# A change to a kernel

A Trainium2 kernel in Tile. Each change is traced through the code before it is run; then its result is given, and at the end why.

## The inputs

The reference program's inputs, by name, type and shape:

~~~text
x: float32 [4, 56, 56, 96]
L0_conv_norm_w: float32 [96]
L0_conv_norm_b: float32 [96]
L0_conv_in_w: float32 [384, 96]
L0_conv_out_w: float32 [96, 192]
L0_conv_ssm_dtw: float32 [4, 192, 12]
L0_conv_ssm_dtb: float32 [4, 192]
L0_conv_ssm_xw: float32 [4, 44, 192]
L0_conv_ssm_Alog: float32 [4, 192, 16]
L0_conv_ssm_D: float32 [4, 192]
L0_conv_dir_w: float32 [4]
L0_conv_norm2_w: float32 [96]
L0_conv_norm2_b: float32 [96]
L0_conv_ffn_w1: float32 [384, 96]
L0_conv_ffn_b1: float32 [384]
L0_conv_ffn_w2: float32 [96, 384]
L0_conv_ffn_b2: float32 [96]
L1_conv_dw_w: float32 [96, 1, 3, 3]
L1_conv_dw_b: float32 [96]
L1_conv_bn1_g: float32 [96]
L1_conv_bn1_b: float32 [96]
L1_conv_bn1_m: float32 [96]
L1_conv_bn1_v: float32 [96]
L1_conv_pw_w: float32 [96, 96]
L1_conv_pw_b: float32 [96]
L1_conv_bn2_g: float32 [96]
L1_conv_bn2_b: float32 [96]
L1_conv_bn2_m: float32 [96]
L1_conv_bn2_v: float32 [96]
L1_conv_ln_g: float32 [96]
L1_conv_ln_b: float32 [96]
L1_conv_in_proj_w: float32 [384, 96]
L1_conv_conv_w: float32 [192, 1, 3, 3]
L1_conv_conv_b: float32 [192]
L1_conv_x_proj_w: float32 [4, 38, 192]
L1_conv_dt_w: float32 [4, 192, 6]
L1_conv_dt_b: float32 [4, 192]
L1_conv_A_logs: float32 [768, 16]
L1_conv_Ds: float32 [768]
L1_conv_out_norm_g: float32 [192]
L1_conv_out_norm_b: float32 [192]
L1_conv_out_proj_w: float32 [96, 192]
L1_conv_fus_w: float32 [96, 192]
L1_conv_fus_b: float32 [96]
L1_conv_fus_ln_g: float32 [96]
L1_conv_fus_ln_b: float32 [96]
L2_attn_Wqkv: float32 [96, 288]
L2_attn_bqkv: float32 [288]
L2_attn_Wff: float32 [96, 96]
L2_attn_bff: float32 [96]
L2_ffn_W1: float32 [384, 96]
L2_ffn_b1: float32 [384]
L2_ffn_W2: float32 [96, 384]
L2_ffn_b2: float32 [96]
L3_attn_Wqkv: float32 [96, 288]
L3_attn_bqkv: float32 [288]
L3_attn_Wff: float32 [96, 96]
L3_attn_bff: float32 [96]
L3_ffn_W1: float32 [384, 96]
L3_ffn_b1: float32 [384]
L3_ffn_W2: float32 [96, 384]
L3_ffn_b2: float32 [96]
~~~

## The kernel

This version passes the check below. Parts that the changes do not touch are left out, as marked.

~~~python
from contextlib import ExitStack
from itertools import chain, cycle
import numpy as np
import concourse.bass as bass
import concourse.tile as tile
from concourse import mybir
from concourse._compat import with_exitstack
from concourse.masks import make_identity
F32 = mybir.dt.float32
F16 = mybir.dt.float16
BF16 = mybir.dt.bfloat16
F8 = mybir.dt.float8e5
AF = mybir.ActivationFunctionType
ALU = mybir.AluOpType
AX = mybir.AxisListType
NB = 4
HS = 56
L = HS * HS
C = 96
DI = 192
NS = 16
NE = 2
NG = 3
NQ = 4
NT = 112
CW = 448
CR = CW // HS
NCW = L // CW
CS = 448
ROW = CS + 2
WIDE = NG * ROW + 2
INNER = slice(2, CS + 2)
NCS = L // CS
RANK = (12, 6)
NW, LATE_NW = 13, 20
NWIN = 5
OWN = ()
OWN_TAIL = ()
SPARE = (0.9, 2.4)
ACT_LIMIT, PE_LIMIT = 4.0, 7.0
BANKS, LATE_BANKS = 2, 4
DEPTH, LATE_DEPTH = 3, 6
WARM, PER_P = 6.8, 1.6
ORDER = (((0, 0), (0, 1), (1, 0), (1, 1)), ((0, 1), (1, 0), (1, 1), (0, 0)))
WD = NE * 128 + NE * C + NE + NE * NQ * NG
EXP_AND_LN = 6
class Cols:
    def __init__(self, rows):
        self.rows, self.parts, self.at, self.n = rows, [], {}, 0
    def add(self, name, a):
        a = np.asarray(a)
        a = a.reshape(a.shape[0], -1)
        if a.shape[0] < self.rows:
            a = np.concatenate([a, np.zeros((self.rows - a.shape[0], a.shape[1]), a.dtype)], 0)
        self.at[name] = (self.n, a.shape[1])
        self.parts.append(a)
        self.n += a.shape[1]
    def array(self):
        return np.ascontiguousarray(np.concatenate(self.parts, 1))
def _in_blocks(w):
    u, z = w[..., :DI], w[..., DI:]
    return np.concatenate([u[..., :128], z[..., :128], u[..., 128:], z[..., 128:]], -1)
def lay_out(i):
    i = {k: np.asarray(v) for k, v in i.items()}
    c96, c128, w96, w128, q96, q128 = Cols(C), Cols(128), Cols(C), Cols(128), Cols(C), Cols(128)
    p0, p1 = "L0_conv_", "L1_conv_"
    for n in ("norm_w", "norm_b", "norm2_w", "norm2_b", "ffn_b2"):
        c96.add("0" + n, i[p0 + n][:, None])
    for n in (
        "dw_b bn1_g bn1_b bn1_m bn1_v pw_b bn2_g bn2_b bn2_m bn2_v ln_g ln_b fus_b fus_ln_g fus_ln_b"
    ).split():
        c96.add("1" + n, i[p1 + n][:, None])
    by_row = lambda w: w.reshape(-1, 32, 3, 3).transpose(2, 1, 0, 3).reshape(C, -1)
    c96.add("1conv_w", by_row(np.concatenate([np.reshape(i[p1 + n], (-1, 9)) for n in ("conv_w", "dw_w")])))
    for l in "23":
        c96.add(l + "bq", i[f"L{l}_attn_bqkv"][:C, None])
# ... lines 77 to 79 left out
    scan = (
        (i[p0 + "ssm_xw"], i[p0 + "ssm_dtw"], i[p0 + "ssm_dtb"], i[p0 + "ssm_Alog"], i[p0 + "ssm_D"]),
        (
            i[p1 + "x_proj_w"],
            i[p1 + "dt_w"],
            i[p1 + "dt_b"],
            i[p1 + "A_logs"].reshape(4, DI, NS),
            i[p1 + "Ds"].reshape(4, DI),
        ),
    )
    wd = np.zeros((2, 4, 128, WD), np.float32)
    for l, (xw, dw, db, al, dd) in enumerate(scan):
        r = RANK[l]
        for k in range(4):
# ... lines 94 to 100 left out
            wt[32 : 32 + r] = dw[k].T
            bias = np.zeros((128, NE), np.float32)
            bias[:C] = db[k].reshape(NE, C).T
            a = al[k].reshape(NE, NG, 32, 4, NQ).transpose(2, 3, 0, 4, 1).reshape(128, -1)
            wd[l, k] = np.concatenate([m.reshape(128, -1), wt, bias, a], 1)
        c128.add(f"{l}D", dd.T.reshape(NE, C, 4).swapaxes(0, 1))
    c128.add("0dir", np.broadcast_to(i[p0 + "dir_w"], (128, 4)))
    c128.add("0b1", i[p0 + "ffn_b1"].reshape(3, 128).T)
    for n, v in (
        ("1conv_b", i[p1 + "conv_b"][:, None]),
        ("1g", i[p1 + "out_norm_g"][:, None]),
        ("1b", i[p1 + "out_norm_b"][:, None]),
    ):
        c128.add(n + "a", v[:128])
        c128.add(n + "b", v[128:])
    w96.add("0in", _in_blocks(i[p0 + "in_w"].T))
    w96.add("1in", _in_blocks(i[p1 + "in_proj_w"].T))
    w96.add("0w1", i[p0 + "ffn_w1"].T)
    w96.add("1pw", i[p1 + "pw_w"])
    f = i[p1 + "fus_w"].T
    w96.add("1fa", f[:C])
    w96.add("1fb", f[C:])
    w96.add("1out", i[p1 + "out_proj_w"])
    w = i[p0 + "out_w"].T
    w128.add("0outa", w[:128])
# ... lines 126 to 137 left out
class Net:
    def __init__(self, ctx, tc, aps, at, out):
        self.tc, self.nc, self.aps, self.at, self.out = tc, tc.nc, aps, at, out
        pool = lambda name, **kw: ctx.enter_context(tc.tile_pool(name=name, **kw))
        self.const = pool("const", bufs=1)
# ... lines 143 to 145 left out
        self.nw, self.nwin, self.depth, self.banks, self.ring = NW, NWIN, DEPTH, BANKS, None
        self.tables = False
        self.both = self.big.tile([C, NE, L], F32, name="U")
        self.U = [self.both[:, e] for e in range(NE)]
        self.Y = [self.big.tile([C, L], F32, name=f"Y{e}") for e in range(NE)]
        self.wp = pool("work", bufs=2)
        self.setup()
        self.dg = None
# ... lines 154 to 159 left out
        d = lambda name, *shape: [self.dram.tile(list(shape), F32, name=f"{name}{i}") for i in range(NB)]
# ... lines 161 to 164 left out
    def open_scans(self):
        self.scan_pool = ExitStack()
        self.sp = self.scan_pool.enter_context(self.tc.tile_pool(name="scan", bufs=2))
    def late(self):
        self.scan_pool.close()
        self.wp = self.pool("late", bufs=2)
        self.nw, self.nwin, self.depth, self.banks = LATE_NW, LATE_DEPTH + 1, LATE_DEPTH, LATE_BANKS
        tags = (("ps", BANKS), ("da0", 1), ("da1", 1), ("da2", 1), ("pp", 1), ("b", 1), ("y", 1))
        self.ring = cycle([t for t in tags for _ in range(t[1])])
    def ps(self):
        tag, bufs = next(self.ring) if self.ring else ("ps", BANKS)
        return self.psum.tile([128, 512], F32, tag=tag, name=tag, bufs=bufs)
    def w(self, rows=128):
        return self.wp.tile([128, CW], F32, tag="w", name="w", bufs=self.nw)[:rows]
    def par(self, group, name):
        a, n = self.at[group][name]
        return self.tiles[group][:, a : a + n]
    def fold(self, name, w, g=None):
        nc = self.nc
        n = w.shape[1]
        o = self.const.tile([C, n], F32, name=name)
        if g is not None:
            nc.vector.tensor_scalar_mul(o, w, g)
            w = o
        ps = self.ps()
        nc.tensor.matmul(ps[:C, :n], self.avg96, w, start=True, stop=True)
        nc.vector.tensor_tensor(o, w, ps[:C, :n], ALU.subtract)
        return o
    def fold_bias(self, name, w, b, extra=None):
        nc = self.nc
        o = self.const.tile([128, 3], F32, name=name)
        ps = self.ps()
        for m in range(3):
            nc.tensor.matmul(ps[:, m : m + 1], w[:, 128 * m : 128 * m + 128], b, start=True, stop=True)
        if extra is None:
            nc.vector.tensor_copy(o, ps[:, :3])
        else:
            nc.vector.tensor_tensor(o, ps[:, :3], extra, ALU.add)
        return o
    def small(self, name, rows, cols, *terms):
        nc = self.nc
        o = self.const.tile([rows, cols], F32, name=name)
        ps = self.ps()
        for i, (a, b) in enumerate(terms):
            nc.tensor.matmul(ps[:rows, :cols], a, b, start=i == 0, stop=i == len(terms) - 1)
        nc.vector.tensor_copy(o, ps[:rows, :cols])
        return o
    def setup(self):
        nc, tc, const = self.nc, self.tc, self.const
        par = self.par
        self.tiles = {}
        for g in ("c96", "c128", "w128"):
            t = const.tile(list(self.aps[g].shape), F32, name=g)
            nc.scalar.dma_start(t, self.aps[g])
            self.tiles[g] = t
        self.qkv = const.tile([C + 1, 2, 3 * C], F32, name="qkv")
        for n in range(2):
            nc.scalar.dma_start(self.qkv[C : C + 1, n, :], self.aps["bqkv"][n : n + 1, :])
        self.ident = const.tile([128, 128], F32, name="ident")
        make_identity(nc, self.ident)
        self.four = const.tile([128, 32], F32, name="four")
        nc.vector.tensor_reduce(self.four, self.ident.rearrange("p (d s) -> p d s", s=4), AX.X, ALU.add)
        self.three = const.tile([C, 32], F32, name="three")
        nc.vector.tensor_reduce(self.three, self.ident[:C, :C].rearrange("p (y d) -> p d y", y=3), AX.X, ALU.add)
        self.avg96 = const.tile([C, C], F32, name="avg96")
        nc.vector.memset(self.avg96, 1.0 / C)
        self.cen96 = const.tile([C, C], F32, name="cen96")
        nc.vector.tensor_tensor(self.cen96, self.ident[:C, :C], self.avg96, ALU.subtract)
        self.avg192 = const.tile([128, C], F32, name="avg192")
        nc.vector.memset(self.avg192, 1.0 / DI)
        self.neg192 = const.tile([128, 128], F32, name="neg192")
        nc.vector.memset(self.neg192, -1.0 / DI)
        self.cen192 = const.tile([128, 128], F32, name="cen192")
        nc.vector.tensor_tensor(self.cen192, self.ident, self.neg192, ALU.add)
        self.power = const.tile([128, 4], F32, name="power")
        nc.vector.memset(self.power, -0.5)
        self.eps = {}
        for e in (1e-5, 1e-6):
            self.eps[e] = const.tile([128, 1], F32, name=f"eps{int(1e6 * e + 0.5)}")
            nc.vector.memset(self.eps[e], e)
        self.mask = const.tile([C, 6, 16], F32, name="mask")
        nc.gpsimd.memset(self.mask, 16.0**-0.5)
        nc.gpsimd.affine_select(
            out=self.mask, in_=self.mask, compare_op=ALU.is_ge, fill=0.0, base=0,
            pattern=[[-16, 6], [0, 16]], channel_multiplier=1,
        )
        nc.gpsimd.affine_select(
            out=self.mask, in_=self.mask, compare_op=ALU.is_ge, fill=0.0, base=15,
            pattern=[[16, 6], [0, 16]], channel_multiplier=-1,
        )
    def fold_weights(self):
        nc, tc, const = self.nc, self.tc, self.const
        par = self.par
        w = const.tile([128, 4], F32, name="wts")
        m = const.tile([128, 1], F32, name="wmax")
        d = par("c128", "0dir")
        nc.vector.tensor_reduce(m, d, AX.X, ALU.max)
        nc.vector.tensor_scalar(w, d, m, None, ALU.subtract)
        nc.scalar.activation(w, w, AF.Exp)
        nc.vector.tensor_reduce(m, w, AX.X, ALU.add)
        nc.vector.reciprocal(m, m)
        nc.vector.tensor_scalar(w, w, m, None, ALU.mult)
        self.cscale = const.tile([128, 4], F32, name="cscale")
        nc.vector.tensor_reduce(m, self.ident[:, : 2 * NS : 2], AX.X, ALU.add)
        nc.vector.tensor_scalar(self.cscale, w, m, None, ALU.mult)
        nc.vector.tensor_scalar(m, m, -1.0, 1.0, ALU.mult, ALU.add)
        nc.vector.tensor_scalar(self.cscale, self.cscale, m, None, ALU.add)
        self.skip = []
        for l in range(2):
            dv = par("c128", f"{l}D")[:C].rearrange("p (e k) -> p e k", e=NE)
            s = const.tile([C, NE], F32, name=f"dsum{l}")
            if l == 0:
                dw = const.tile([C, NE, 4], F32, name="dw")
                nc.vector.tensor_tensor(dw, dv, w[:C].unsqueeze(1).to_broadcast([C, NE, 4]), ALU.mult)
                dv = dw
            nc.vector.tensor_reduce(s, dv, AX.X, ALU.add)
            g = const.tile([C, NE, C], F32, name=f"skip{l}")
            for e in range(NE):
                nc.vector.tensor_scalar_mul(g[:, e], self.ident[:C, :C], s[:, e : e + 1])
            self.skip.append(g)
        bn = {}
        for n, bias in (("bn1", "1dw_b"), ("bn2", "1pw_b")):
            s = const.tile([C, 1], F32, name=n + "s")
            t = const.tile([C, 1], F32, name=n + "t")
            nc.scalar.activation(s, par("c96", f"1{n}_v"), AF.Sqrt, bias=self.eps[1e-5][:C])
            nc.vector.reciprocal(s, s)
            nc.vector.tensor_tensor(s, s, par("c96", f"1{n}_g"), ALU.mult)
            nc.vector.tensor_tensor(t, par("c96", bias), par("c96", f"1{n}_m"), ALU.subtract)
            nc.vector.tensor_tensor(t, t, s, ALU.mult)
            nc.vector.tensor_tensor(t, t, par("c96", f"1{n}_b"), ALU.add)
            bn[n] = (s, t)
        self.bn1 = bn["bn1"]
        self.w1q = const.tile([C, 2, 3, 128], F8, name="w1q")
        self.w2q = const.tile([128, 2, 3, C], F8, name="w2q")
        self.b1q = const.tile([128, 2, 3], F32, name="b1q")
        self.b2q = const.tile([C, 2], F32, name="b2q")
        with tc.tile_pool(name="stage", bufs=1) as st:
            self.sel = const.tile([128, NQ, 128], BF16, name="sel")
            parts = st.tile([128, 128], F32, name="parts")
            nc.vector.tensor_tensor(parts[:, :32], self.ident[:, 64:96], self.ident[:, 96:], ALU.add)
            nc.vector.tensor_tensor(parts[:, :32], parts[:, :32], self.ident[:, :32], ALU.add)
            for q in range(NQ):
                nc.vector.tensor_copy(
                    self.sel[:, q].rearrange("p (d s) -> p d s", s=4),
                    parts[:, 8 * q + 1 : 8 * q + 8 : 2].unsqueeze(1).to_broadcast([128, 32, 4]),
                )
            self.some = self.upper(self.tiles["w128"][:, :CS])
            self.minus = const.tile([128, 64], BF16, name="minus")
            nc.vector.tensor_scalar(self.minus[64:], self.ident[64:, 64:], -1.0, None, ALU.mult)
            self.zeros = const.tile([128, 2 * HS], BF16, name="zeros")
            nc.vector.memset(self.zeros, 0.0)
            t = st.tile([C, 2, 3, 128], F32, name="q96")
            nc.scalar.dma_start(t.rearrange("p l m f -> p (l m f)"), self.aps["q96"])
            nc.vector.tensor_copy(self.w1q, t, saturate=False)
            t = st.tile([128, 2, 3, C], F32, name="q128")
            nc.scalar.dma_start(t.rearrange("p l m f -> p (l m f)"), self.aps["q128"])
            nc.vector.tensor_copy(self.w2q, t, saturate=False)
            for n, l in enumerate("23"):
                t = st.tile([128, 3], F8, name="b1s")
                nc.vector.tensor_copy(t, par("c128", l + "b1"), saturate=False)
                nc.vector.tensor_copy(self.b1q[:, n, :], t)
                t = st.tile([C, 1], F8, name="b2s")
                nc.vector.tensor_copy(t, par("c96", l + "b2"), saturate=False)
                nc.vector.tensor_copy(self.b2q[:, n : n + 1], t)
            t = st.tile(list(self.aps["w96"].shape), F32, name="w96")
# ... lines 330 to 342 left out
            self.wff = const.tile([C, 2, C], F32, name="wff")
            self.wqt = const.tile([C, 2, C], F32, name="wqt")
            for n, l in enumerate("23"):
                f = st.tile([C, 3 * C], F32, name="qkvf")
                w = par("w96", l + "qkv")
                ps = self.ps()
                nc.tensor.matmul(ps[:C, : 3 * C], self.avg96, w, start=True, stop=True)
                nc.vector.tensor_tensor(self.qkv[:C, n], w, ps[:C, : 3 * C], ALU.subtract)
                ps = self.ps()
                nc.tensor.transpose(ps[:C, :C], self.qkv[:C, n, :C], self.ident[:C, :C])
                nc.vector.tensor_copy(self.wqt[:, n], ps[:C, :C])
                nc.vector.tensor_copy(self.wff[:, n], par("w96", l + "ff"))
            s2, t2 = bn["bn2"]
            t = st.tile([C, C], F32, name="pws")
# ... lines 357 to 362 left out
            for n, s in (("a", slice(0, 128)), ("b", slice(128, DI))):
                rows = s.stop - s.start
                y = self.small("wy" + n, rows, C, (out[:, s], par("w96", "1fb")))
                for l, p in ((self.wyg, "1g"), (self.wyb, "1b")):
                    t = const.tile([rows, C], F32, name="w" + p + n)
                    nc.vector.tensor_scalar_mul(t, y, par("c128", p + n)[:rows])
                    l.append(t)
    def in_order(self, a, orient, lo, n):
        a = a.rearrange("p (h w) -> p w h" if orient else "p (h w) -> p h w", w=HS)
        return a[:, lo // HS : (lo + n) // HS, :]
    def pp(self):
        return self.psum.tile([128, 512], F32, tag="pp", name="pp", bufs=1)[:, :CS]
    def project_step(self, ch, e):
        if e == 0:
            ch.ps = self.pp()
        self.nc.tensor.matmul(
            ch.ps.rearrange("p (a b) -> p a b", b=HS), ch.par.wx[:, e],
            self.in_order(self.U[e], ch.orient, ch.c * CS, CS), start=e == 0, stop=e == NE - 1,
        )
    def parameters(self, ch):
        nc, sp = self.nc, self.sp
        if ch.step == 0:
            self.p = p = Step()
            wd = sp.tile([128, WD], F32, name="wd")
# ... lines 387 to 393 left out
            p.na = sp.tile([128, NE, NQ, NG], F32, name="na")
            p.carry = sp.tile([128, NE, NQ, NG], F32, name="carry")
        ch.par = self.p
    def inputs(self, ch):
        if ch.opening:
            assert ch.c in self.loaded
        elif ch.first:
            assert (ch.l, ch.i) in self.ready
        for n in [ch.c] if ch.opening else range(NCS)[:: -1 if ch.rev else 1] if ch.first else ():
            a = slice(n * CS, (n + 1) * CS)
            for e in range(NE):
                self.nc.sync.dma_start(self.U[e][:, a], self.ud[ch.i][C * e : C * e + C, a])
    def rows(self, ch):
        nc, sp, p = self.nc, self.sp, ch.par
        if ch.step == 0:
            na = p.na.rearrange("p e q g -> p (e q g)")
            nc.scalar.activation(na, p.alog, AF.Exp)
            nc.scalar.mul(na, na, -1.0)
        ch.cf = sp.tile([128, CS], F32, name="cf", bufs=3)
        if ch.l == 0:
            nc.scalar.activation(ch.cf, ch.ps, AF.Copy, scale=self.cscale[:, ch.k : ch.k + 1])
        else:
            nc.scalar.copy(ch.cf, ch.ps)
    def step_size(self, ch, e):
        rows = slice(32, 32 + RANK[ch.l])
        ch.pd = self.pp()[:C]
        self.nc.tensor.matmul(ch.pd, ch.par.wt[rows, C * e : C * e + C], ch.cf[rows], start=True, stop=True)
    def softplus(self, ch, e):
        scalar = self.nc.scalar
        if e == 0:
            ch.dtc = self.shifted(C, NE, "dtc", 1)
        scalar.activation(ch.dtc[:, e], ch.pd, AF.Exp, bias=ch.par.dtb[:, e : e + 1])
        if e == NE - 1:
            scalar.activation(ch.dtc, ch.dtc, AF.Ln, bias=1.0)
    def shifted(self, rows, n, name, bufs=2):
        t = self.sp.tile([rows, 2 + n * CS], F32, name=name, bufs=bufs)
        return t[:, 2:].rearrange("p (n t) -> p n t", t=CS)
    def times_u(self, ch):
        ch.duc = self.sp.tile([C, NE, CS], F32, name="duc", bufs=1)
        u = self.both.rearrange("p e (h w) -> p e w h" if ch.orient else "p e (h w) -> p e h w", w=HS)
        lo = ch.c * CS // HS
        in_rows = lambda t: t.rearrange("p e (a b) -> p e a b", b=HS)
        self.nc.gpsimd.tensor_tensor(in_rows(ch.duc), in_rows(ch.dtc), u[:, :, lo : lo + CS // HS], ALU.mult)
    def park(self, t):
        d = self.dram.tile([NE, 32, NG, CS], F32, tag="dd", name="dd", bufs=6)
        for g in range(NG):
            self.nc.sync.dma_start(d[:, :, g].rearrange("e d t -> d e t"), t[32 * g : 32 * g + 32])
        return d
    def spread(self, t, d):
        rows = d.rearrange("d g t -> d (g t)").unsqueeze(1).to_broadcast([32, 4, NG * CS])
        self.nc.sync.dma_start(t.rearrange("p g t -> p (g t)"), rows)
    def spread_dt(self, ch, e):
        ch.dt.append(self.sp.tile([128, NG, CS], F32, name="dt"))
        self.spread(ch.dt[e], ch.dtd[e])
    def spread_du(self, ch, e):
        ch.du.append(self.shifted(128, NG, "du"))
        self.spread(ch.du[e], ch.dud[e])
    def groups(self, t, at):
        return t[:, at : at + NG * ROW].rearrange("p (g t) -> p g t", t=ROW)
    def fetch(self, ch, q):
        t = self.sp.tile([128, 2, CS], F32, name="cb", bufs=5)
        rows = ch.cd[8 * q : 8 * q + 8].rearrange("(s k) t -> s (k t)", k=2)
        self.nc.sync.dma_start(
            t.rearrange("p k t -> p (k t)"), rows.unsqueeze(0).to_broadcast([32, 4, 2 * CS])
        )
        ch.cb.append(t)
    def prepare(self, ch, o):
        nc = self.nc
        if o == -14:
            self.parameters(ch)
        if o == (-14 if ch.opening else -12):
            self.inputs(ch)
        if o == -9:
            ch.cd = self.dram.tile([2 * NS, CS], F32, tag="cd", name="cd", bufs=3)
# ... lines 468 to 481 left out
    def prepare_on_scalar(self, ch, o):
        if o == -10:
            self.rows(ch)
        elif o in (-9, -8):
            part = slice(64 if o == -9 else 96, 128)
            self.nc.scalar.copy(ch.cf[part], ch.ps[part])
        elif o in (-7, -6):
            self.softplus(ch, o + 7)
    def on_tensor(self, ch, o):
        for e in self.projected(ch, o):
            self.project_step(ch, e)
        if o in (-10, -9):
            self.less(ch, 64 if o == -10 else 96)
        elif o in (-8, -7):
            self.step_size(ch, o + 8)
    def projected(self, ch, o):
        return () if o not in (-12, -11) else (o + 12,) if not ch.first else (0, 1) if o == -11 else ()
    def less(self, ch, at):
        self.nc.tensor.matmul(
            ch.ps[at:], self.minus[at:, at - 64 :], self.upper(ch.cf[at:]), start=False, stop=True, skip_group_check=True
        )
    def spread_b(self, ch, q):
        ps = self.psum.tile([128, 512], F32, tag="b", name="b", bufs=1)[:, :CS]
        self.nc.tensor.matmul(ps, self.sel[:, q], self.upper(ch.cf), start=True, stop=True)
        return ps
    def upper(self, x):
        return x.bitcast(BF16).rearrange("p (t h) -> p t h", h=2)[:, :, 1]
    def scans(self):
        nc, sp = self.nc, self.sp
        chunks = []
        for l in range(2):
            for i in range(NB):
                for n, (orient, rev) in enumerate(ORDER[l]):
                    for step in range(NCS):
                        ch = Step()
                        ch.l, ch.i, ch.orient, ch.rev, ch.step = l, i, orient, rev, step
                        ch.k = 2 * orient + rev if l == 0 else orient + 2 * rev
                        ch.c = NCS - 1 - step if rev else step
                        ch.n, ch.first = n, n == 0 and step == 0
                        ch.skip = n == 0
# ... lines 522 to 526 left out
        per = NE * NQ
        da = [self.psum.tile([128, 512], F32, name=f"da{g}")[:, : CS + 4] for g in range(NG)]
        for t in da:
            nc.vector.memset(t, 0.0)
        def steps(n):
            return [(ch, n - per * j) for j, ch in enumerate(chunks[max(0, n // per) : n // per + 3], max(0, n // per))]
        def ahead(n):
            for ch, o in steps(n):
                self.on_tensor(ch, o)
# ... lines 536 to 545 left out
        def decay(n, g):
            if n < len(rounds):
                ch, e, q = rounds[n]
                nc.scalar.activation(da[g][:, INNER], ch.dt[e][:, g], AF.Exp, scale=ch.par.na[:, e, q, g : g + 1])
        def column(t, at):
            return t[:, at : at + 2 * ROW + 1 : ROW]
        def carried(n):
            if n < len(rounds):
                ch, e, q = rounds[n]
                hs[n] = sp.tile([128, WIDE], F32, name="h", bufs=3)
                if not ch.step:
                    return
                nc.scalar.copy(column(hs[n], ROW if ch.rev else 1), ch.par.carry[:, e, q])
        def kept(n):
            ch, e, q = rounds[n]
            if ch.step < NCS - 1:
                nc.scalar.copy(ch.par.carry[:, e, q], column(hs[n], 2 if ch.rev else CS + 1))
        def own(n):
            ch, e, q = rounds[n]
            return NQ * e + q in (OWN_TAIL if ch.l and ch.i else OWN)
        hs, bs = {}, {}
        def tokens(t):
            return self.groups(t, 2)[:, :, :CS]
        def begin(n):
            if n < len(rounds):
                ch, e, q = rounds[n]
                bs[n] = self.spread_b(ch, q)
                if not own(n):
                    nc.gpsimd.tensor_tensor(tokens(hs[n])[:, 2], ch.du[e][:, 2], ch.cb[q][:, 1], ALU.mult)
        def products(n):
            ch, e, q = rounds[n]
            for g in range(3 if own(n) else 2):
                nc.vector.tensor_tensor(tokens(hs[n])[:, g], ch.du[e][:, g], bs[n], ALU.mult)
        def scan(n, g):
            ch, e, q = rounds[n]
            c = 1 if ch.step else 0
            way = slice(CS + 1 + c, 1, -1) if ch.rev else slice(2 - c, CS + 2)
            h = hs[n][:, g * ROW :]
            nc.vector.tensor_tensor_scan(h[:, way], da[g][:, way], h[:, way], 0.0, ALU.mult, ALU.add)
# ... lines 585 to 587 left out
        self.exp_and_ln()
        self.tables = True
        for g in range(NG):
            decay(0, g)
        late = []
        for n, (ch, e, q) in enumerate(rounds):
# ... lines 594 to 602 left out
            for c, o in steps(n):
                self.prepare_on_scalar(c, o)
            ended = late.pop(0) if len(late) == 2 else None
            if ended:
                self.keep_busy(ended[2])
# ... lines 608 to 623 left out
            hc = sp.tile([128, NG, CS], F32, name="hc", bufs=3)
            nc.gpsimd.tensor_tensor(
                hc, tokens(hs[n]), ch.cb[q][:, 0].unsqueeze(1).to_broadcast([128, NG, CS]), ALU.mult,
            )
            late.append((ch, e, q, hc))
# ... lines 629 to 631 left out
        self.keep_sums(ch, e, q)
        yield "C", len(rounds), 0
    def keep_busy(self, q):
        if q:
            self.add_zeros(int(max(0.0, WARM - self.work) + 0.5))
        self.work = 0.0
    def add_zeros(self, n):
        for _ in range(n):
            self.nc.tensor.matmul(self.y[:C], self.zeros[:, :C], self.some, start=False, stop=False)
    def add_up(self, ch, e, q, hc):
        nc = self.nc
        if q == 0:
            self.y = self.psum.tile([128, 512], F32, tag="y", name="y", bufs=1)[:, :CS]
            o = self.y[:C].rearrange("p (a b) -> p a b", b=HS)
            a, w = (self.U[e], self.skip[ch.l][:, e]) if ch.skip else (self.Y[e], self.ident[:C, :C])
            nc.tensor.matmul(o, w, self.in_order(a, ch.orient, ch.c * CS, CS), start=True, stop=False)
            self.add_zeros(2)
        for n, g in enumerate((0, 1, 2, 2)):
            nc.tensor.matmul(
                self.y[32 * n : 32 * n + 32], self.four, hc[:, g], start=n == 3, stop=n == 3 or q == NQ - 1,
            )
    def keep_sums(self, ch, e, q):
        y = self.in_order(self.Y[e], ch.orient, ch.c * CS, CS)
        self.nc.scalar.copy(y, self.y[:C].rearrange("p (a b) -> p a b", b=HS))
        if ch.n < 3:
            return
        s = slice(ch.c * CS, (ch.c + 1) * CS) if ch.orient == 0 else slice(0, L)
        if ch.orient == 0 or ch.last:
            self.nc.sync.dma_start(self.yd[ch.i][C * e : C * e + C, s], self.Y[e][:, s])
        if e == NE - 1:
            self.kept = (ch.l, ch.i, ch.step + 1)
    def factor(self, *x):
        xc = self.ps()[:C, :CW]
        for n, t in enumerate(x):
            self.nc.tensor.matmul(xc, self.cen96, t, start=n == 0, stop=n == len(x) - 1)
        return xc
    def exp_and_ln(self):
        scalar = self.nc.scalar
        scalar.add_instruction(
            mybir.InstLoadActFuncSet(
                name=self.nc.get_next_instruction_name(), engine=mybir.EngineType.Activation, act_func_set_id=EXP_AND_LN
            )
        )
    def squares(self, xc):
        sq = self.w(xc.shape[0])
        self.nc.scalar.activation(sq, xc, AF.Square)
        return sq
    def spread_factor(self, eps, *terms):
        nc = self.nc
        if self.ring:
            ps, f = self.ps()[:C, :CW], terms[0][0][:C]
            for n, (sq, avg) in enumerate(terms):
                nc.tensor.matmul(ps, avg, sq, start=n == 0, stop=n == len(terms) - 1)
            yield "F1 a1.2"
            nc.scalar.activation(f, ps, AF.Ln, bias=self.eps[eps][:C])
            nc.scalar.activation(f, f, AF.Exp, scale=-0.5)
            yield "C0"
            return f
        ps = self.ps()
        blocks = [slice(q * NT, (q + 1) * NT) for q in range(4)]
        for q, b in enumerate(blocks):
            for n, (sq, avg) in enumerate(terms):
                nc.tensor.matmul(ps[:NT, q : q + 1], sq[:, b], avg[:, :1], start=n == 0, stop=n == len(terms) - 1)
        rs = self.wp.tile([NT, 4], F32, name="rs", bufs=12)
        if not self.tables:
            yield "F0 a.3"
            nc.scalar.activation(rs, ps[:NT, :4], AF.Identity, bias=self.eps[eps][:NT])
            nc.gpsimd.tensor_tensor(rs, rs, self.power[:NT], ALU.pow)
            yield "C1 p2.4"
        else:
            yield "F1 a.6"
            nc.scalar.activation(rs, ps[:NT, :4], AF.Ln, bias=self.eps[eps][:NT])
            nc.scalar.activation(rs, rs, AF.Exp, scale=-0.5)
            yield "C1 p2.4"
        ps = self.ps()[:C, :CW]
        for q, b in enumerate(blocks):
            nc.tensor.matmul(
                ps[:, b], rs[:, q : q + 1].to_broadcast([NT, C]), self.ident[:NT, :NT], start=True, stop=True
            )
        return ps
    def normed(self, eps, x, held, out=None):
        xc = self.factor(x)
        yield "F0 a.5"
        sq = self.squares(xc)
        yield "C1 p1"
        f = yield from self.spread_factor(eps, (sq, self.avg96))
        yield f"C{held}"
        out = self.w(C) if out is None else out
        self.nc.vector.tensor_tensor(out, x, f, ALU.mult)
        return out
    def project(self, l, i, xr, s):
        nc = self.nc
        b = self.in_b[l]
        d = (self.ud, self.md)[l][i]
        yield "C2 p2.6"
        ps = []
        for m in (1, 2):
            ps.append(self.ps()[:, :CW])
            nc.tensor.matmul(ps[-1], self.in_w[l][:, 128 * m : 128 * m + 128], xr, start=True, stop=True)
        yield "F1 a3.8"
        t = [self.w(), self.w()]
        nc.scalar.activation(t[0], ps[0], AF.Silu, bias=b[:, 1:2])
        nc.scalar.activation(t[1][64:], ps[1][64:], AF.Silu, bias=b[64:, 2:3])
        self.exp_and_ln()
        yield "F0 a.6"
        nc.scalar.activation(t[1][:64], ps[1][:64], AF.Identity, bias=b[:64, 2:3])
        yield "C1 p1.3"
        p = self.ps()[:, :CW]
        nc.tensor.matmul(p, self.in_w[l][:, :128], xr, start=True, stop=True)
        yield "F0 a.6"
        nc.sync.dma_start(self.zd[i][:128, s], t[0])
        nc.sync.dma_start(self.zd[i][128:, s], t[1][64:])
        nc.sync.dma_start(d[128:, s], t[1][:64])
        t = self.w()
        nc.scalar.activation(t, p, AF.Identity, bias=b[:, 0:1])
        yield "C0"
        nc.sync.dma_start(d[:128, s], t)
    def get(self, d, rows, s):
        t = self.w(rows)
        self.nc.sync.dma_start(t, d[:, s])
        return t
    def diagonals(self, w):
        t = self.wp.tile([C, 3 * NG, 3, 32], F32, name="dg", bufs=1)
        out = []
        for n in range(w.shape[1] // 3):
            for x in range(3):
                self.nc.gpsimd.tensor_scalar_mul(t[:, n, x], self.three, w[:, 3 * n + x : 3 * n + x + 1])
                yield "F0"
            out.append(t[:, n])
        return out
    def conv(self, diag, parts):
        for n, x in enumerate((1, 0, 2)):
            dx = x - 1
            x0, x1 = max(0, -dx), min(HS, HS - dx)
            for block, win, ps, r0, rows in parts:
                o = ps.rearrange("p (a b) -> p a b", b=HS)
                self.nc.tensor.matmul(
                    o[:, :, x0:x1], diag[block][:, x], win[:, r0 : r0 + rows, x0 + dx : x1 + dx],
                    start=n == 0, stop=n == 2,
                )
    def window(self, d, block, c, n=2):
        t = self.wp.tile([C, 2, CR, HS], F32, name="win", bufs=self.nwin)
        rows = d[32 * block : 32 * block + 32 * n].rearrange("(b r) t -> r b t", r=32)
        for y in range(3):
            a = (c * CR + y) * HS
            self.nc.sync.dma_start(
                t[32 * y : 32 * y + 32, :n].rearrange("p b u v -> p b (u v)"), rows[:, :, a : a + CW]
            )
        return t
    def overlap(self, part, n, depth=9, ready=lambda c: True):
        live, c = [], 0
        while live or c < n:
            if self.slot == "C" and c < n and len(self.live) < min(depth, self.depth) and ready(c):
                live.append([part(c), "C0", 0])
                self.live.append(live[-1])
                c += 1
            chosen = []
            for g in live:
# ... lines 790 to 794 left out
                if place[0] == self.slot and held <= self.banks and self.room(act, pe):
                    self.spend(act, pe)
                    g[2] = new
                    chosen.append((act, len(chosen), g))
            for act, n_, g in sorted(chosen):
                g[1] = next(g[0], None)
# ... lines 801 to 804 left out
    def spend(self, act, pe):
        self.work += PER_P * pe
        self.backlog = [a + b for a, b in zip(self.backlog, (act, pe))]
    def half_round(self):
        self.backlog = [max(0.0, a - b) for a, b in zip(self.backlog, SPARE)]
    def room(self, act, pe):
        a, p = self.backlog
        return not self.paced or (act == 0 or a + act <= ACT_LIMIT) and (pe == 0 or p + pe <= PE_LIMIT)
    def load(self, i):
        nc = self.nc
        def part(c):
            s = slice(c * CW, (c + 1) * CW)
            t = self.w(NT)[:, : 4 * C].rearrange("q (t c) -> q t c", t=4)
            nc.sync.dma_start(t, self.aps["x"][i, s].rearrange("(t q) c -> q t c", q=NT))
            yield "C0"
            yield "C1 p2.6"
            ps = self.ps()[:C, :CW]
            for q in range(4):
                nc.tensor.transpose(ps[:, q * NT : (q + 1) * NT], t[:, q, :], self.ident[:NT, :NT])
            yield "F0 a.5"
            x = self.w(C)
            nc.scalar.copy(x, ps)
            yield "C1 p1.3"
            nc.sync.dma_start(self.xd[i][:, s], x)
            xr = yield from self.normed(1e-6, x, 0)
# ... lines 830 to 837 left out
    def middle(self, i):
# ... lines 839 to 845 left out
        def part(c):
            s = slice(c * CW, (c + 1) * CW)
            d, z = self.yd[i], self.zd[i]
            ya, yb, za, zb = self.get(d[:128], 128, s), self.get(d[128:], 64, s), self.get(z[:128], 128, s), self.get(z[128:], 64, s)
            x = self.get(self.xd[i], C, s)
            yield "C0"
            yield "C0"
            nc.gpsimd.tensor_tensor(ya, ya, za, ALU.mult)
            nc.gpsimd.tensor_tensor(yb, yb, zb, ALU.mult)
            yield "C1 p2.6"
            ps = self.ps()[:C, :CW]
            nc.tensor.matmul(ps, par("w128", "0outa"), ya, start=True, stop=False)
            nc.tensor.matmul(ps, par("w128", "0outb")[:64], yb, start=False, stop=True)
            yield "C1 p1.3"
            nc.vector.tensor_tensor(x, x, ps, ALU.add)
            xr = yield from self.normed(1e-6, x, 1)
            g, ps = [], [self.ps()[:, :CW]]
            nc.tensor.matmul(ps[0], self.w1[:, :128], xr, start=True, stop=True)
            yield "F0 a3.2"
            g.append(self.w())
            nc.scalar.activation(g[0], ps[0], AF.Gelu, bias=self.b1[:, :1])
            self.exp_and_ln()
            yield "C2 p2.6"
            for m in (1, 2):
                ps.append(self.ps()[:, :CW])
                nc.tensor.matmul(ps[m], self.w1[:, m * 128 : (m + 1) * 128], xr, start=True, stop=True)
            yield "F0 a3.8"
            for m in (1, 2):
                g.append(self.w())
                nc.scalar.activation(g[m], ps[m], AF.Gelu, bias=self.b1[:, m : m + 1])
            self.exp_and_ln()
            yield "C1 p3.9"
            ps = self.ps()[:C, :CW]
            for m in range(3):
                nc.tensor.matmul(ps, w2[:, m, :], g[m], start=m == 0, stop=m == 2)
            yield "C1 p1.3"
            nc.vector.scalar_tensor_tensor(x, ps, par("c96", "0ffn_b2"), x, ALU.add, ALU.add)
            nc.sync.dma_start(self.xd[i][:, s], x)
# ... lines 884 to 889 left out
        def convolve(c):
            s = slice(c * CW, (c + 1) * CW)
            wins = [self.window(self.mw[i], n, c) for n in (0, 2)]
            yield "C0"
# ... lines 894 to 896 left out
            win = self.window(self.mw[i], 4, c)
            yield "F0 a3.2"
            t = self.w()
            nc.scalar.activation(t, ps, AF.Silu, bias=par("c128", "1conv_ba"))
            self.exp_and_ln()
            yield "C1 p2"
            ps = self.ps()
            o = [ps[64 * h : 64 * h + 64, : CW // 2] for h in range(2)]
# ... lines 905 to 908 left out
            nc.sync.dma_start(self.ud[i][:128, s], t)
            yield "F0 a3.4"
            t = self.w(64)
            for h in range(2):
                nc.scalar.activation(
                    t[:, h * CW // 2 : (h + 1) * CW // 2], o[h], AF.Silu, bias=par("c128", "1conv_bb")[:64]
                )
            self.exp_and_ln()
# ... lines 917 to 920 left out
    def run(self, part):
        got = []
        def whole(_):
            yield "C1"
            got.append((yield from part))
        yield from self.overlap(whole, 1)
        return got[0]
    def branch(self, i):
        nc = self.nc
        def part(c):
            s = slice(c * CW, (c + 1) * CW)
            z = self.zd[i]
            wins = [self.window(self.xw[i], n, c, min(2, NG - n)) for n in (0, 2)]
# ... lines 934 to 938 left out
            self.conv(self.dg, parts)
            yield "F0 a.7"
            fo = self.w(C)
            nc.scalar.activation(fo, ps, AF.Relu, bias=self.bn1[1], scale=self.bn1[0])
            yield "C1 p3.9"
            ps = self.ps()[:C, :CW]
            nc.tensor.matmul(ps, self.wc, fo, start=True, stop=False)
            nc.tensor.matmul(ps, self.wyb[0], za, start=False, stop=False)
            nc.tensor.matmul(ps, self.wyb[1], zb, start=False, stop=True)
            yield "F0 a.6"
            nc.scalar.activation(fo, ps, AF.Identity, bias=self.bf)
            yield "C0"
            nc.sync.dma_start(self.fd[i][:, s], fo)
        yield from self.overlap(part, NCW, 2)
    def fuse(self, i):
        nc = self.nc
        par = self.par
        def part(c):
            s = slice(c * CW, (c + 1) * CW)
            d, z = self.yd[i], self.zd[i]
            za, zb = self.get(z[:128], 128, s), self.get(z[128:], 64, s)
            ya, yb = self.get(d[:128], 128, s), self.get(d[128:], 64, s)
            yield "C0"
            yield "C1 p2.6"
            pa = self.ps()[:, :CW]
            nc.tensor.matmul(pa, self.cen192, ya, start=True, stop=False)
            nc.tensor.matmul(pa, self.neg192[:64], yb, start=False, stop=True)
            yield "F1 a.5"
            sa = self.squares(pa)
            yield "C1 p2.6"
            nc.vector.tensor_tensor(za, za, pa, ALU.mult)
            pb = self.ps()[:64, :CW]
            nc.tensor.matmul(pb, self.neg192[:, :64], ya, start=True, stop=False)
            nc.tensor.matmul(pb, self.cen192[:64, :64], yb, start=False, stop=True)
            yield "F1 a.5"
            nc.scalar.activation(yb, pb, AF.Square)
            yield "C1 p1.5"
            nc.vector.tensor_tensor(zb, zb, pb, ALU.mult)
            fo = self.get(self.fd[i], C, s)
            f = yield from self.spread_factor(1e-5, (sa, self.avg192), (yb, self.avg192[:64]))
            yield "F0 a.5"
            rs = self.w(C)
            nc.scalar.copy(rs, f)
            yield "C1 p2.6"
            ps = self.ps()[:C, :CW]
            nc.tensor.matmul(ps, self.wyg[0], za, start=True, stop=False)
            nc.tensor.matmul(ps, self.wyg[1], zb, start=False, stop=True)
            yield "C1 p2.6"
            nc.vector.tensor_tensor(rs, rs, ps, ALU.mult)
            xc = self.factor(fo, rs)
            yield "F0 a1.1"
            sq = self.squares(xc)
            nc.scalar.activation(fo, xc, AF.Copy, scale=par("c96", "1fus_ln_g"))
            yield "C1 p1"
            f = yield from self.spread_factor(1e-5, (sq, self.avg96))
            yield "C1"
            nc.vector.tensor_tensor(fo, fo, f, ALU.mult)
            x = self.get(self.xd[i], C, s)
            yield "C0"
            nc.gpsimd.tensor_tensor(x, fo, x, ALU.add)
            yield "F0 a.5"
            nc.scalar.activation(x, x, AF.Identity, bias=par("c96", "1fus_ln_b"))
            yield "C1 p1.3"
            nc.sync.dma_start(self.md[i][:C, s], x)
            yield from self.gram(0, i, c, x, s)
        yield from self.overlap(part, NCW, ready=lambda c: self.kept >= (1, i, c + 1))
    def attend(self, i):
        nc = self.nc
        par = self.par
        for n in range(2):
            wq, bq = yield from self.run(self.attention(n, self.g.pop(i)))
            def ffn(c):
                s = slice(c * CW, (c + 1) * CW)
                d = self.md[i][:C]
                x, xr = self.get(d, C, s), self.get(self.xrd[i], C, s)
                yield "C0"
                yield "C1 p1.3"
                ps = self.ps()[:C, :CW]
                nc.tensor.matmul(ps, wq, xr, start=True, stop=True)
                yield "C1 p1.3"
                nc.vector.scalar_tensor_tensor(x, ps, bq, x, ALU.add, ALU.add)
                xc = self.factor(x)
                yield "F0 a1.1"
                sq = self.squares(xc)
                xs = self.w(C)
                nc.scalar.copy(xs, xc)
                yield "C1 p1"
                f = yield from self.spread_factor(1e-5, (sq, self.avg96))
                yield "C1 p.6"
                xq = self.wp.tile([C, CW], F8, name="xq", bufs=self.depth)
                nc.vector.tensor_tensor(xq, xs, f, ALU.mult, saturate=False)
                hq = self.wp.tile([128, 3, CW], F8, name="hq", bufs=self.depth)
                def relu(m, ps):
                    h = self.wp.tile([128, CW], F16, name="h", bufs=2)
                    if m == 1 and self.ring:
                        nc.vector.tensor_copy(h, ps)
                        nc.vector.tensor_scalar(h, h, self.b1q[:, n, m : m + 1], 0.0, ALU.add, ALU.max)
                        nc.vector.tensor_copy(hq[:, m], h, saturate=False)
                        return
                    nc.scalar.copy(h, ps)
                    nc.scalar.activation(h, h, AF.Relu, bias=self.b1q[:, n, m : m + 1])
                    nc.scalar.activation(hq[:, m], h, AF.Copy, saturate=False)
                ps = self.ps()[:, :CW]
                nc.tensor.matmul(ps, self.w1q[:, n, 0, :], xq, start=True, stop=True)
                yield "F0 a1.7"
                relu(0, ps)
                yield "C2 p1.2"
                ps = []
                for m in (1, 2):
                    ps.append(self.ps()[:, :CW])
                    nc.tensor.matmul(ps[-1], self.w1q[:, n, m, :], xq, start=True, stop=True)
                yield "F0 a3.3"
                for m in (1, 2):
                    relu(m, ps[m - 1])
                yield "C1 p1.5"
                ps = self.ps()[:C, :CW]
                for m in range(3):
                    nc.tensor.matmul(ps, self.w2q[:, n, m, :], hq[:, m], start=m == 0, stop=m == 2)
                yield "F0 a1.1"
                y = self.wp.tile([C, CW], F16, name="yq", bufs=self.depth - 1)
# ... lines 1059 to 1079 left out
    def gram(self, n, i, c, x, s):
        nc = self.nc
        xr = self.wp.tile([C + 1, CW], F32, name="xra", bufs=self.depth)
# ... lines 1083 to 1086 left out
        ps = self.ps()
# ... lines 1088 to 1093 left out
        ps = self.ps()[:m, :m]
# ... lines 1095 to 1098 left out
        if c == 0:
            self.g[i] = self.wp.tile([m, m], F32, name="gram", bufs=3)
# ... lines 1101 to 1103 left out
    def attention(self, n, g):
        nc = self.nc
        m = C + 1
        def step(rows, *terms):
            ps = self.ps()[:rows, :C]
            nc.tensor.matmul(ps, *terms, start=True, stop=True)
            o = self.wp.tile([m, C], F32, tag="at", name="at", bufs=2)[:rows]
            return ps, o
        ps, gv = step(m, g, self.qkv[:, n, 2 * C :])
        yield "C1"
        nc.vector.tensor_copy(gv, ps)
        ps, kv = step(C, gv, self.qkv[:, n, C : 2 * C])
        yield "C1"
        nc.vector.tensor_tensor(kv, ps, self.mask.rearrange("p a b -> p (a b)"), ALU.mult)
        ps, p = step(C, kv, self.wff[:, n])
# ... lines 1119 to 1121 left out
        ps = self.ps()[:C, :1]
        nc.tensor.matmul(ps, p, self.par("c96", l + "bq"), start=True, stop=True)
        yield "C1"
        bq = self.wp.tile([C, 1], F32, name="bq", bufs=2)
        nc.vector.tensor_tensor(bq, ps, self.par("c96", l + "bff"), ALU.add)
        ps, _ = step(C, self.wqt[:, n], p)
        yield "C0"
        wq = self.wp.tile([C, C], F32, name="wq", bufs=2)
# ... lines 1130 to 1134 left out
def tile_net(ctx: ExitStack, tc: tile.TileContext, aps, at, out):
    net = Net(ctx, tc, aps, at, out)
    def go_on(lanes):
        return [lane for lane in lanes if next(lane, lane) is not lane]
    def alone(lanes, until=lambda: False):
        net.slot, net.paced = "C", False
        while lanes and not until():
            lanes = go_on(lanes)
            net.slot = "CF"[net.slot == "C"]
        return lanes
# ... lines 1145 to 1153 left out
    E = mybir.EngineType
# ... lines 1155 to 1168 left out
def kernel(**inputs):
# ... lines 1170 to 1172 left out
    data, at = lay_out(inputs)
    nc = _bacc.Bacc("TRN2", target_bir_lowering=False, num_devices=1, dynamic_dma_scratch_size=4096)
    arrays, aps = {}, {}
    for name, a in data.items():
        arrays[f"in_{name}_dram"] = a
        aps[name] = nc.dram_tensor(
            f"in_{name}_dram", a.shape, mybir.dt.from_np(a.dtype), kind="ExternalInput"
        ).ap()
    out = nc.dram_tensor("out_0_dram", (NB, L, C), mybir.dt.from_np(dtype), kind="ExternalOutput").ap()
# ... lines 1182 to 1186 left out
~~~

## The check

Each version is built for the chip and then run in the instruction-level simulator with its race detector on. The run must end, and the outputs must be finite and agree with the reference within bounds. A version can fail by a data race, a semaphore race, a deadlock, NaN or inf, wrong values, a read of memory that it has not written, or a refusal by the build. The simulator fills memory that was never written with NaN and refuses most reads of bytes that still belong to an earlier tile. Tile gives a tile its slot at its first write; tiles of one tag take their slots in the order in which the code first writes them, while other ready work may be reordered; a deadlock over slots is found when the kernel is built.

## Change 1, to the kernel above

~~~diff
--- before.py
+++ after.py
@@ -232,6 +232,9 @@
         nc.vector.tensor_tensor(self.cen96, self.ident[:C, :C], self.avg96, ALU.subtract)
         self.avg192 = const.tile([128, C], F32, name="avg192")
         nc.vector.memset(self.avg192, 1.0 / DI)
+        self.pick = const.tile([128, C], F32, name="pick")
+        nc.vector.tensor_reduce(self.pick[:, :1], self.ident[:, ::32], AX.X, ALU.add)
+        nc.vector.tensor_copy(self.pick[:, 1:], self.pick[:, :1].to_broadcast([128, C - 1]))
         self.neg192 = const.tile([128, 128], F32, name="neg192")
         nc.vector.memset(self.neg192, -1.0 / DI)
         self.cen192 = const.tile([128, 128], F32, name="cen192")
@@ -689,20 +692,30 @@
             return f
         ps = self.ps()
         blocks = [slice(q * NT, (q + 1) * NT) for q in range(4)]
+        if self.tables:
+            for n, (sq, avg) in enumerate(terms):
+                for q, b in enumerate(blocks):
+                    nc.tensor.matmul(
+                        ps[32 * q : 32 * q + 32, :NT], avg[:, :32], sq[:, b], start=n == 0, stop=n == len(terms) - 1
+                    )
+            rs = self.wp.tile([128, NT], F32, name="rsb", bufs=4)
+            yield "F1 a.6"
+            nc.scalar.activation(rs, ps[:, :NT], AF.Ln, bias=self.eps[eps])
+            nc.scalar.activation(rs, rs, AF.Exp, scale=-0.5)
+            yield "C1 p1.4"
+            ps = self.ps()[:C, :CW]
+            for q, b in enumerate(blocks):
+                r = slice(32 * q, 32 * q + 32)
+                nc.tensor.matmul(ps[:, b], self.pick[r], rs[r], start=True, stop=True)
+            return ps
         for q, b in enumerate(blocks):
             for n, (sq, avg) in enumerate(terms):
                 nc.tensor.matmul(ps[:NT, q : q + 1], sq[:, b], avg[:, :1], start=n == 0, stop=n == len(terms) - 1)
-        rs = self.wp.tile([NT, 4], F32, name="rs", bufs=12)
-        if not self.tables:
-            yield "F0 a.3"
-            nc.scalar.activation(rs, ps[:NT, :4], AF.Identity, bias=self.eps[eps][:NT])
-            nc.gpsimd.tensor_tensor(rs, rs, self.power[:NT], ALU.pow)
-            yield "C1 p2.4"
-        else:
-            yield "F1 a.6"
-            nc.scalar.activation(rs, ps[:NT, :4], AF.Ln, bias=self.eps[eps][:NT])
-            nc.scalar.activation(rs, rs, AF.Exp, scale=-0.5)
-            yield "C1 p2.4"
+        rs = self.wp.tile([NT, 4], F32, name="rs", bufs=3)
+        yield "F0 a.3"
+        nc.scalar.activation(rs, ps[:NT, :4], AF.Identity, bias=self.eps[eps][:NT])
+        nc.gpsimd.tensor_tensor(rs, rs, self.power[:NT], ALU.pow)
+        yield "C1 p2.4"
         ps = self.ps()[:C, :CW]
         for q, b in enumerate(blocks):
             nc.tensor.matmul(
~~~

### Trace

1. The hunks in order.
- Hunk 1, `setup`: a new const tile `pick` [128, 96] fp32, 384 bytes a partition, written by one `tensor_reduce` and one `tensor_copy` on VectorE from `ident`.
- Hunk 2a, `spread_factor`: a new branch for `self.tables` true and `self.ring` unset. The means go to `ps[32q:32q+32, :112]` in one "ps" bank. A new tag "rsb" [128, 112] with bufs=4 holds the factor. Four matmuls with `pick[r]` and `rs[r]` write a second "ps" tile.
- Hunk 2b: the old path keeps only the Identity and `pow` form. Tag "rs" goes from bufs=12 to bufs=3.

2. `pick`. `ident[:, ::32]` is columns 0, 32, 64, 96. The sum over them is 1 on partitions 0, 32, 64, 96 and 0 elsewhere. The copy reads column 0 and writes columns 1 to 95, so source and destination do not overlap. All 96 columns are written in `setup`, before any lane calls `spread_factor`.

3. Is the new branch reached? `scans` sets `self.tables = True` after `self.exp_and_ln()`, and `self.ring` stays None until `late()`. `middle` calls `normed`, and `fuse` waits on `self.kept >= (1, i, c + 1)`, which `keep_sums` sets during the scans. The removed `else` branch served exactly this phase. The lane order in `tile_net` is left out, but the printed lines put norms of the scan phase on the new branch.

4. First group of matmuls, one term (`normed`). `avg96[:, :32]` is [96, 32], and `sq[:, b]` is [96, 112] with b = 0:112, 112:224, 224:336, 336:448. The output for q = 0..3 is partitions 0-31, 32-63, 64-95, 96-127, columns 0:112. Each of the 32 partitions gets the mean square of token 112q + j. Both operands start at partition 0, so all four share one row tile and differ by column tile. `add_up` already writes `self.y[32 * n : 32 * n + 32]` with the same placement of outputs by quadrant, and step 5 checks the flags separately.

5. Two terms (`fuse`): `(sa, avg192)` with K = 128, and `(yb, avg192[:64])` with K = 64. The order is n=0 with q = 0..3 and start=True, then n=1 with q = 0..3 and start=False. Does the start at q=1 clear the bits of q=0? The Trainium skill, "PSUM — Partial Sum Buffer", states that a first matmul clears the bank only on the quadrants it writes, and that groups in different quadrants of one bank are independent. Each q owns one quadrant, so the n=1 matmul adds onto its own partial sum. Both terms start at row 0, so this group does not mix row positions. Whether the builder accepts four interleaved open groups in one tile, the Trainium skill does not say.

6. `rs` in "rsb". `ps[:, :NT]` covers 128 partitions by 112 columns, all written in step 4, so nothing unwritten is read. `self.eps[eps]` is [128, 1] and matches the partition count. The argument of Ln is a mean of squares plus eps and is positive. Exp with scale -0.5 gives the inverse root, which is finite. The tile is written after "F1" and last read after the next "C1". At most depth 3 parts hold one, for a single half-round each, against 4 slots. Space is 4 × 448 = 1792 bytes, less 9 small "rs" slots. The total cannot be formed because pool lines are left out.

7. Second group, values. `pick[r]` is [32, 96] with only its first row equal to 1. `rs[r]` is [32, 112]. The output `ps[:, b]` is [96, 112], with out[m, j] = rs[32q, j], the factor for token 112q + j. All 448 columns are written, and start=True on each only clears bits, since nothing accumulates. The arithmetic agrees with the old path.

8. Second group, placement. The operands start at SBUF partitions 0, 32, 64, 96 for q = 0..3. The Trainium skill, "TensorE: Matmul & The Clock Gate", states that the row tile follows the operands' start partition, that 0, 32, 64 and 96 are legal, and that K=32 matmuls in distinct row groups run concurrently, starting about 4 ns apart. The four outputs are columns 0:112, 112:224, 224:336 and 336:448 fp32, which is bytes 0 to 1792 of a single 2 KiB bank. All four write partitions 0-95, so quadrants 0, 1 and 2 are shared.

9. Does anything separate these four writes? They are consecutive instructions in `for q, b in enumerate(blocks)`, with no other engine between them and no wait. Their column ranges are disjoint, so no data dependency joins them, and Tile gives two TensorE instructions queue order only. Queue order fixes start and end order but allows overlap. The Trainium skill, "PSUM — Partial Sum Buffer", states that different row tiles cannot access one bank at the same time, that software must synchronise them, and that such writes of one tiling mode into one bank × quadrant raise the collision error. The old path used `rs[:, q : q + 1].to_broadcast([NT, C])` with `ident[:NT, :NT]`, all from partition 0, which is one row tile. The change introduces four row tiles writing one bank with nothing ordering them. This is a bank conflict on every call of the new branch.

10. Comparison with mixed rows in the passing code. `less` uses rows from 64 or 96, but it reads `ch.cf`, which ScalarE copies out of `ch.ps` between those matmuls, so semaphores separate them. `step_size` takes a fresh `self.pp()` tile each time. Neither case excuses step 9.

11. Tag "rs" at bufs=3. It is now used only on the path chosen before `self.tables` is set. Each tile is written after "F0" and read after the following "C1", and `overlap` admits at most `self.depth` = 3 live parts through `len(self.live) < min(depth, self.depth)`. Three slots cover three parts, and the readers are written in the code before a fourth writer, so no slot cycle forms. The removed `else` block had no explicit waits. The cost "p2.4" becoming "p1.4" alters pacing only.

12. Weighing. Values, shapes and initialisation close in steps 2 to 7, and the slot counts close in steps 6 and 11. The fault in steps 8 and 9 is structural and does not depend on the schedule: four K=32 matmuls from row tiles 0, 32, 64 and 96 write one PSUM bank on shared quadrants with queue order alone. A build refusal over SBUF space is possible but rests on unseen lines and ranks below. The forecast is a PSUM bank conflict at the first norm of the scan phase.

Verdict before the run: it fails with a data race (chance of passing: 17 in 100).

### Result

The version failed with a data race.

~~~text
PsumBankConflict: PSUM bank conflict (core 0): PE WRITE(ps_836) and the earlier PE WRITE(ps_836) both use PSUM bank 0, partitions 0-31, and nothing orders them: the earlier instruction is PE instruction #204 and engine PE is only synchronized with PE instructions through #184. PSUM collision: two Tensor Engine matmuls from different row tiles (stationary operands at SBUF partitions 0 and 32, tiling mode 32x128) write the same PSUM bank quadrant (partitions 0-95 and 0-95) without ordering. The PE array runs different row tiles of one tiling mode concurrently; on trn2 this is NRT error 1004 (PSUM_COLLISION) at 4 or more fp32 columns per matmul and silently wrong sums at 1-2 columns.
Prior Instruction I-837 :  PE Matmult out=[dt.float32@ps_836_set:[[512, 96], [1, 112]]] in=[dt.float32@rsb_799_set:[[112, 32], [1, 112]], dt.float32@pick_96_set:[[96, 32], [1, 96]]] start_tensor_calc=True stop_tensor_calc=True tile_size=(32, 128) tile_position=(0, 0) 
Current Instruction I-838 :  PE Matmult out=[dt.float32@ps_836_set+112:[[512, 96], [1, 112]]] in=[dt.float32@rsb_799_set+3584:[[112, 32], [1, 112]], dt.float32@pick_96_set+3072:[[96, 32], [1, 96]]] start_tensor_calc=True stop_tensor_calc=True tile_size=(32, 128) tile_position=(32, 0) 
~~~

## Trying a fix

Steps 8 and 9 found this: I-837 and I-838 write ps_836 in bank 0 from row tiles (0, 0) and (32, 0), because `pick[r]` and `rs[r]` start at partitions 0 and 32. All four selections need one row tile, with a stationary operand that singles out row 32q.

~~~diff
--- before.py
+++ after.py
@@ -706,6 +706,6 @@
             ps = self.ps()[:C, :CW]
             for q, b in enumerate(blocks):
-                r = slice(32 * q, 32 * q + 32)
-                nc.tensor.matmul(ps[:, b], self.pick[r], rs[r], start=True, stop=True)
+                row = self.ident[:, 32 * q : 32 * q + 1].to_broadcast([128, C])
+                nc.tensor.matmul(ps[:, b], row, rs, start=True, stop=True)
             return ps
         for q, b in enumerate(blocks):
~~~

Column 32q of `ident`, broadcast to 96 columns, contracts all 128 written, finite rows of `rs` and returns row 32q exactly as intended. All four matmuls start at partition 0 and use one row tile, so queue order suffices. The old path already broadcast a stationary column. `pick` stays allocated but loses its reader, and no space is added. The remaining risk is the two-term group in `fuse`, whose four interleaved quadrants the run may not have reached. Chance of passing: 82 in 100.

The patched version passed the check.

The run confirms that one row tile removes the conflict and that the four-quadrant groups which the run reached pass the simulator. That the two-term group of `fuse` runs on this branch rests on the left-out lane order. The patched version was not run on a chip. The patch cures the fault by changing the operands and adds no wait. One row tile is not the only cure, as the try's "need one row tile" suggests: a wait between the matmuls, or a PSUM bank for each row tile, would also keep them apart. `pick` has no printed reader left, so its lines in `setup` could go.

## Why change 1 failed

Different row tiles must not access one PSUM bank at once, and software has to synchronise them. The rule stands in the Trainium skill, "PSUM — Partial Sum Buffer". Before the change, `rs[:, q : q + 1]` and `ident[:NT, :NT]` all started at partition 0, one row tile, so queue order sufficed. At 112 fp32 columns per matmul a chip would be harmed too, with error 1004 (not run).

The trace in hindsight. Step 9 decided it, on step 8's placement. Two side remarks are too strong. Step 6 says a part holds its "rsb" tile "for a single half-round each", but `overlap` moves a part on only if `held <= self.banks and self.room(act, pe)`, so a paced part can hold it longer. Step 11 says the new cost "alters pacing only", but `spend` also adds it to `self.work`, from which `keep_busy` sets the number of `add_zeros` matmuls; those add zeros, so no value changes. Neither bears on the verdict.

Two doubts are settled in the tools: the build accepted the SBUF space (step 6), and the four interleaved groups (step 5) passed the build and the simulator. The patched version keeps those groups, "rsb" at bufs=4 and "rs" at bufs=3, so the conclusions of steps 5, 6 and 11 on groups and slots held in its run.

Steps 3, 6, 10 and 11 rested partly on left-out lines: the lane order in `tile_net`, the number of lanes sharing `self.live`, the call order in `scans`, and slot release in `overlap`.

To carry over. When a change slices matmul operands at different start partitions (0, 32, 64, 96), check whether any two of them write the same PSUM bank on shared quadrants with nothing but queue order between them. Disjoint columns and TensorE queue order do not separate different row tiles of one tiling mode.
